# A change to a kernel

A Trainium2 kernel in raw Bass. Each change is traced through the code before it is run; then its result is given, and at the end why.

## The inputs

From the reference program:

~~~python
kernel_name = 'mk_prb_d1_jaxref_r8_9a9192'
~~~

The reference program's inputs, by name, type and shape:

~~~text
L0_attn_x: float32 [8, 1024, 128]
L0_attn_Wq: float32 [16, 128]
L0_attn_bq: float32 [16]
L0_attn_Wk: float32 [16, 128]
L0_attn_bk: float32 [16]
L0_attn_Wv: float32 [128, 128]
L0_attn_bv: float32 [128]
L0_attn_gamma: float32 [1]
L0_ffn_norm_weight: float32 [128]
L0_ffn_router_weight: float32 [16, 128]
L0_ffn_router_bias: float32 [16]
L0_ffn_fc1_weight: float32 [12, 512, 128]
L0_ffn_fc1_bias: float32 [12, 512]
L0_ffn_fc2_weight: float32 [12, 128, 512]
L0_ffn_fc2_bias: float32 [12, 128]
L0_ffn_constant_vectors: float32 [2, 128]
~~~

## The kernel

This version passes the check below. Parts that the changes do not touch are left out, as marked.

~~~python
from contextlib import ExitStack
import concourse.bass as bass
from concourse import mybir
F32 = mybir.dt.float32
BF16 = mybir.dt.bfloat16
I32 = mybir.dt.int32
ALU = mybir.AluOpType
ACT = mybir.ActivationFunctionType
AX = mybir.AxisListType
P = 128
B, M, C = 8, 1024, 128
T = B * M
NT = T // P
TB = M // P
H, DV, DQ = 8, 16, 2
HG = 4
NHG = H // HG
GT = 4
LAGS = 6
GW = GT * P
HALF = 512
QP = H * DQ
KROW = 64
HP = 32
PROWS = KROW + 3 * QP
NPROD = 3 * 3 * DQ
NROW = NPROD + 1
TILE = 64
ONES = TILE - 2
DIRS = 16
E, E_MLP, FFN = 16, 12, 512
FC = FFN // P
CAP = T * 2 // E
SLOTS = E_MLP * CAP
ST = CAP // P
SKIP = float(1 << 20)
BELOW = 1e30
EPS = 1e-5
SLOPE = 0.2
BH = 3
STORES = ((0,), (1,), (2, 3), (4, 5), (6, 7))
NG = T // P // 2
TAKEN = 1
NQ = M // HALF
PAIRS = HG // 2
NPB = NHG * NQ
UP = TB * PAIRS
NUB = NPB * UP
RING = 3
AHEAD = 2
BUFS = 4
GB = 2
EVAC = 4
TURN = 6
DENOM = 12
FINISH = 13
C_ID, C_TRI, C_KDIR, C_PDIR, C_RDIR, C_BO = 0, 128, 256, 384, 512, 640
C_DESC, C_SCALE, NCONST = 672, 688, 689
# ... lines 59 to 64 left out
    step = 2 * math.pi / DIRS
    for j in range(DIRS):
        u = np.array([math.cos(j * step), math.sin(j * step)])
        before = np.array([math.cos((j - 1) * step), math.sin((j - 1) * step)])
        after = np.array([math.cos((j + 1) * step), math.sin((j + 1) * step)])
# ... lines 70 to 83 left out
def build(nc, x, consts, w_qk, b_qk, w_vr, b_v, r_b, n_w, n_w_row, w1t, b1, w2t, b2, cvec, gamma, out):
    parts_dram = nc.dram_tensor("parts_dram", [2, NROW * H, T], BF16, kind="Internal").ap()
    disp = nc.dram_tensor("disp", [SLOTS, C], F32, kind="Internal").ap()
    eout = nc.dram_tensor("eout", [SLOTS, C], F32, kind="Internal").ap()
    with ExitStack() as ctx:
        def sb(name, shape, dt=F32):
            return ctx.enter_context(nc.sbuf_tensor(name, shape, dt))
        def sem(name):
            return ctx.enter_context(nc.semaphore(name))
# ... lines 93 to 108 left out
        onesb = sb("onesb", [P, P], BF16)
        bst = sb("bst", [P, NT, 6])
        st = sb("st", [P, 8, NT])
        (mean, var, rstd, r2, s4, s5, s6, s7) = (st[:, k, :] for k in range(8))
        y_scale, y_bias = s6, s4
        xs = sb("xs", [P, 2, GT, C])
        parts = sb("parts", [P, 2, 3, GW], BF16)
        hat1 = sb("hat1", [P, GW], BF16)
        hat = sb("hat", [P, 2, GW], BF16)
        kmax2 = sb("kmax2", [P, 2])
        kmax = sb("kmax", [P, 1])
        bok = sb("bok", [P, HP], BF16)
        ub = sb("ub", [2 * HP, GW])
        shift = sb("shift", [2 * HP, GW], BF16)
        kz = sb("kz", [P, NHG, PAIRS, M], BF16)
        q2 = sb("q2", [P, NHG, M], BF16)
        w1 = sb("w1", [P, 4 * FFN])
        vp = sb("vp", [P, NHG, TB, HG, 32])
        pr = sb("pr", [P, BUFS, HG, HALF])
        ot = sb("ot", [P, 2, HALF])
        rg = sb("rg", [P, GT, HG])
        att = sb("att", [P, 2, GT, HG, DV])
        rowones = sb("rowones", [1, M], BF16)
        ef = pr[:].rearrange("p k g m -> p (k g m)").rearrange("p (a m) -> p a m", m=M)
        xnt, v32 = (ef[:, 4 + k, :].rearrange("p (u m) -> p u m", u=2) for k in range(2))
        rem = ot
        lg = sb("lg", [P, NT, E])
        idx = sb("idx", [P, 2, NT], I32)
        idxs = sb("idxs", [P, 2, TB], I32)
        co = sb("co", [P, 5, NT])
        pflat = parts[:].rearrange("p u k m -> p (u k m)").bitcast(F32)
        rt = [ef[:, k, :] for k in range(2 * HG)]
        ex = rt[1]
        rbf = [rt[k // 2].bitcast(BF16)[:, (k % 2) * NT * E:(k % 2 + 1) * NT * E] for k in range(4 * HG)]
        oh1, oh2, rank_of, reset, cnt, incl = rbf[4:10]
        prod = rt[5], rt[6]
        small = rt[7].rearrange("p (k t) -> p k t", t=NT)
        top, total, inv, total2 = (small[:, k, :] for k in range(4))
        second = total2
        gate, rank, at, keep, tmp = (small[:, k:k + 2, :] for k in (4, 6, 8, 10, 12))
        rank_b = small[:, 14, :].bitcast(BF16).rearrange("p (k t) -> p k t", k=2)
        hs, dt_, yo = ef[:, 0:4, :], ef[:, 4, :], ef[:, 7, :]
        dd = [xs[:].rearrange("p u t c -> p (u t c)"), ef[:, 5, :]]
        b2s = pflat[:, 0:2 * C].rearrange("p (u c) -> p u c", c=C)
        g1 = xs[:].rearrange("p u (t k) c -> p u t k c", k=2)
        ps = ctx.enter_context(nc.psum_tensor("ps", [P, 8, HALF], F32))
        ps_t, ps_qk, ps_v, ps_p = ps[:, 0, :], ps[:, 1, :], ps[:, 2:4, :], ps[:, 6:8, :]
        ps_ku, ps_u = ps[:, 4, :], ps[0:2 * HP, 5, :]
        ring = [ps[:, 2 * k:2 * k + 2, :] for k in range(RING)]
        acc = [ps[:, 2 * RING + k, :] for k in range(2)]
        ps_acc = ps[:, 6:8, :]
        names = ("x_in0 x_in1 x_in2 x_in3 x_in4 x_in5 x_in6 x_in7 w_in zero_in const_rdy bns stat_d stat_a stat_rdy "
                 "xn_rdy tr_rdy xnt_rdy qk_rdy proj_rdy "
                 "v_rdy y_upd hi_rdy rem_rdy mid_rdy lo_rdy xn2_rdy v_evac lg_rdy parts_out0 parts_out1 dir_rdy ext_rdy "
                 "kmax_rdy bok_rdy hat1_rdy hat_rdy u_rdy ub_rdy shift_rdy shift_out0 shift_out1 "
                 "qz_init weighted gate_rdy row_step route max_rdy off_rdy reset_rdy r_exp cnt_rdy pos_rdy ztile init_rdy kz_init "
                 "ld0 ld1 vp_rdy s1 relu s2 exps pv acc_evac o_rdy rg_rdy att_rdy y_att "
                 "scat staged pool_step carry "
                 "ed0 ed1 etr edt fc1 gel fc2 yo_rdy yo_out gath0 gath1 comb final").split()
        S = {n: sem(n) for n in names}
        block = ctx.enter_context(nc.Block())
        DV1 = DV + 1
        NLOAD = 16 * 3 * HG
        GS = 2 * NT
        def wait_done(engine, name, count):
            if not (isinstance(count, int) and count <= 0):
                engine.wait_ge(S[name], count)
        def groups(engine, step, meanwhile={}):
            def locate(b, u):
                def at(lag):
                    before, v = (lag - u + 1) // 2, (u - lag) % 2
                    if isinstance(b, int) and not 0 <= 2 * b + u - lag < 2 * B:
                        return None
                    return b - before, v, 2 * (b - before) + v
                return at
            for n in range(LAGS):
                step(locate(n // 2, n % 2))
            with engine.Fori(LAGS // 2, B) as b:
                for u in range(2):
                    step(locate(b, u))
            for n in range(LAGS):
                step(locate(B + n // 2, n % 2))
                if n in meanwhile:
                    meanwhile[n]()
        ONE = 1
        FROM_ONE = ("gel", "yo_rdy", "yo_out")
        CO0 = 2
        def unit_of(i):
            p, n = divmod(i, UP)
            return p, p // NQ % NHG, p % NQ, n // PAIRS, n % PAIRS
        def pass_at(b, hg, qh):
            return (b * NHG + hg) * NQ + qh
        @block.sync
        def _(sp):
            for b in range(B):
                sp.dma_start(y[:, bass.ts(b, TB), :],
                             x[bass.ts(b, M), :].rearrange("(t p) c -> p t c", p=P)).then_inc(S[f"x_in{b}"], 16)
            sp.wait_ge(S["init_rdy"], 1)
            sp.wait_ge(S["ztile"], 1)
# ... lines 208 to 215 left out
            def store_parts(at):
# ... lines 217 to 226 left out
                if at(5):
                    b, u, n = at(5)
                    if u == 1:
                        sp.wait_ge(S["shift_rdy"], b + 1)
                        for v in range(2):
                            sp.dma_start(parts_dram[0, NPROD * H:NROW * H, bass.ds(b * M + v * GW, GW)],
                                         shift[HP * v:HP * v + H, :]).then_inc(S[f"shift_out{v}"], 16)
            groups(sp, store_parts)
            for u in range(2):
                sp.wait_ge(S[f"parts_out{u}"], 64 * B)
                sp.wait_ge(S[f"shift_out{u}"], 16 * B)
            sp.wait_ge(S["kz_init"], 16 * NHG * HG)
            def load_operands(b, hg):
                if b > 0:
                    sp.wait_ge(S["s2"], UP * (pass_at(b - 1, hg, NQ - 1) + 1))
                for g in range(HG):
                    h = hg * HG + g
                    tok = bass.ts(b, M)
                    krows = parts_dram[1, :, tok].rearrange("(r h) t -> h r t", h=H)[h]
                    qrows = parts_dram[0, :, tok].rearrange("(r h) t -> h r t", h=H)[h]
# ... lines 247 to 251 left out
            def store_sequence(s):
                sp.wait_ge(S["comb"], CO0 + TB // GB * (s + 1))
                sp.sem_inc(S["carry"], 1)
                sp.wait_ge(S["y_att"], NPB * (s + 1))
                sp.dma_start(out[bass.ts(s, M), :].rearrange("(t p) c -> p t c", p=P),
                             y[:, bass.ts(s, TB), :]).then_inc(S["final"], 16)
            for b in range(BH):
                for hg in range(NHG):
# ... lines 260 to 262 left out
            def load_expert(e, u):
                for dst, src in ((w1[:, (2 * u) * FFN:(2 * u + 1) * FFN], w1t[bass.ds(e, 1), :, :].rearrange("a p f -> p (a f)")),
                                 (w1[:, (2 * u + 1) * FFN:(2 * u + 2) * FFN], w2t[bass.ds(e, 1), :, :].rearrange("a p f -> p (a f)")),
                                 (b1s[:, u, :], b1[bass.ds(e, 1), :, :].rearrange("a p f -> p (a f)")),
                                 (b2s[:, u, :], b2[bass.ds(e, 1), :].partition_broadcast(P)),
                                 (dd[u], disp[bass.ds(e * CAP, CAP), :].rearrange("(p j) c -> p (j c)", p=P))):
                    sp.dma_start(dst, src).then_inc(S[f"ed{u}"], 16)
            def store_expert(e):
                sp.wait_ge(S["yo_rdy"], ONE + e + 1)
                sp.dma_start(eout[bass.ds(e * CAP, CAP), :].rearrange("(p j) c -> p (j c)", p=P),
                             yo).then_inc(S["yo_out"], 16)
# ... lines 274 to 292 left out
        def _(pool):
# ... lines 294 to 299 left out
            pool.memset(q2[:].rearrange("p a m -> p (a m)").bitcast(F32), 0.0).then_inc(S["qz_init"], 1)
            def prologue(at):
                if at(1):
                    b, u, n = at(1)
                    pool.wait_ge(S["hi_rdy"], n + 1)
                    wait_done(pool, "lo_rdy", n - 1)
                    pool.tensor_tensor(rem[0:PROWS, u, :], v32[0:PROWS, u, :], parts[0:PROWS, u, 0, :],
                                       ALU.subtract).then_inc(S["rem_rdy"], 1)
                if at(1):
                    b, u, n = at(1)
                    pool.wait_ge(S["mid_rdy"], n + 1)
                    pool.tensor_tensor(parts[0:PROWS, u, 2, :], rem[0:PROWS, u, :], parts[0:PROWS, u, 1, :],
                                       ALU.subtract).then_inc(S["lo_rdy"], 1)
            groups(pool, prologue)
            pool.wait_ge(S["zero_in"], 16 * E_MLP)
            restarts = reset.rearrange("p (e t) -> p e t", t=NT)
            pool.memset(restarts[:, :, 1:NT], 1.0)
            pool.memset(restarts[:, :, 0:1], 0.0).then_inc(S["reset_rdy"], 1)
            pool.wait_ge(S["v_evac"], 2 * B)
            pool.wait_ge(S["y_upd"], 2 * B)
            pool.wait_ge(S["xn2_rdy"], 2 * B)
            pool.wait_ge(S["zero_in"], 16 * E_MLP)
            def value_rows(b, hg):
                if b > 0:
                    pool.wait_ge(S["pv"], TB * (pass_at(b - 1, hg, NQ - 1) + 1))
                pool.tensor_copy(vp[:, hg, :, :, 0:DV1],
                                 va[:, bass.ts(b, TB), hg * HG:(hg + 1) * HG, :]).then_inc(S["vp_rdy"], 1)
            def add_attention(p):
                b, hg, qh = p // NPB, p // NQ % NHG, p % NQ
                pool.wait_ge(S["att_rdy"], p + 1)
                ys = y[:, bass.ds(b * TB + qh * GT, GT), hg * HG * DV:(hg + 1) * HG * DV]
                pool.tensor_tensor(ys, ys, att[:, p % 2, :, :, :].rearrange("p t g d -> p t (g d)"),
                                   ALU.add).then_inc(S["y_att"], 1)
            def stage(s, count):
                pool.tensor_copy(idxs[:], idx[:, :, bass.ds(s * TB, TB)]).then_inc(S["staged"], 1)
                pool.wait_ge(S["staged"], count)
                pool.sem_inc(S["carry"], 1)
            def paced(p, j, count):
                pool.wait_ge(S["exps"], UP * p + 1 + j * (UP - 3) // count)
                pool.sem_inc(S["carry"], 1)
            def share(p, first, last, total):
                n = last - first - TAKEN
                q = min(p - first, n)
                return range(q * total // n, min(q + 1, n) * total // n)
# ... lines 344 to 369 left out
            def combine(g, added):
# ... lines 371 to 380 left out
                for c in range(2):
                    pool.wait_ge(S["weighted"], 2 * g + 1 + c)
                    pool.sem_inc(S["carry"], 1)
                    pool.tensor_tensor(yt, yt, rows[:, :, c, :], ALU.add).then_inc(S["comb" if c else "weighted"], 1)
            def gather(p):
                mine = share(p, BH * NPB, B * NPB, NG)
                for j, g in enumerate(mine):
                    new = g % (TB // GB) == 0
                    if g > 0 and new:
                        combine(g - 1, max(p - 1, BH * NPB))
                    fetch(g, p, j, len(mine))
                    if g > 0 and not new:
                        combine(g - 1, max(p - 1, BH * NPB))
                    if g == NG - 1:
                        combine(g, max(p - 1, BH * NPB))
            def attention(b0, b1, move):
                for p in range(b0 * NPB, b1 * NPB):
                    b = p // NPB
                    if p % NPB == 0:
                        value_rows(b, 1)
                    if p % NPB == NQ and b + 1 < B:
                        value_rows(b + 1, 0)
                    move(p)
                    if p > b0 * NPB:
                        settle(p - 1)
                settle(b1 * NPB - 1)
            def settle(p):
                if p >= BH * NPB:
                    done = share(p + 1, BH * NPB, B * NPB, NG)
                    pool.wait_ge(S["comb"], CO0 + (NG if done.stop == NG else max(done.stop - 1, 0)))
                add_attention(p)
            value_rows(0, 0)
            count = 0
            def link(ins):
                nonlocal count
                count += 1
                ins.then_inc(S["row_step"], 1)
                pool.wait_ge(S["row_step"], count)
# ... lines 419 to 433 left out
            with pool.Fori(0, B) as b:
# ... lines 435 to 437 left out
                for k in range(3):
                    weight = co[:, 2 + k, tiles].unsqueeze(2).broadcast_to([P, TB, C])
                    what = xb if k == 0 else cv[:, k - 1, :].unsqueeze(1).broadcast_to([P, TB, C])
                    pool.tensor_tensor(xb, what, weight, ALU.mult).then_inc(S["pool_step"], 1)
                    pool.wait_ge(S["pool_step"], 7 * b + 2 * k + 1)
                    pool.sem_inc(S["carry"], 1)
                    pool.tensor_tensor(yb, yb, xb, ALU.add).then_inc(S["pool_step"], 1)
                    pool.wait_ge(S["pool_step"], 7 * b + 2 * k + 2)
                    pool.sem_inc(S["carry"], 1)
                pool.tensor_tensor(yb, yb, bvg[:].unsqueeze(1).broadcast_to([P, TB, C]), ALU.add
                                   ).then_inc(S["pool_step"], 1)
            pool.wait_ge(S["yo_out"], ONE + 16 * E_MLP)
            attention(BH, B, gather)
        @block.scalar
        def _(act):
            for dst, src in ((cst[:], consts), (wqk[:], w_qk), (bqk[0:PROWS, :], b_qk), (wvr[:], w_vr),
                             (bvg[:], b_v.partition_broadcast(P)), (rb[:], r_b.partition_broadcast(P)), (nw[:], n_w),
                             (nwr[:], n_w_row.partition_broadcast(P)), (gam[:], gamma.partition_broadcast(P)),
                             (cv[:], cvec.partition_broadcast(P))):
                act.dma_start(dst, src).then_inc(S["w_in"], 16)
            act.wait_ge(S["stat_d"], 1)
            act.activation(rstd, s4, ACT.Sqrt).then_inc(S["stat_a"], 1)
            act.wait_ge(S["stat_d"], 2)
            act.activation(r2, s5, ACT.Sqrt).then_inc(S["stat_a"], 1)
            act.wait_ge(S["init_rdy"], 1)
            act.wait_ge(S["const_rdy"], 4)
            def prologue(at):
                if at(3):
                    b, u, n = at(3)
                    act.wait_ge(S["dir_rdy"], n + 1)
                    wait_done(act, "hat_rdy", n)
                    act.activation(hat1[:], ps_p[:, 0, :], ACT.Relu).then_inc(S["hat1_rdy"], 1)
                if at(6):
                    b, u, n = at(6)
                    if u == 1:
                        act.wait_ge(S["u_rdy"], n + 1)
                        wait_done(act, "shift_rdy", b)
                        act.copy(ub[:], ps_u).then_inc(S["ub_rdy"], 1)
                if at(1):
                    b, u, n = at(1)
                    act.wait_ge(S["qk_rdy"], n + 1)
                    wait_done(act, "rem_rdy", n - 1)
                    act.activation(v32[0:PROWS, u, :], ps_qk[0:PROWS, :], ACT.Identity, bias=bqk[0:PROWS, 0:1],
                                   scale=cst[0:PROWS, C_SCALE:C_SCALE + 1]).then_inc(S["v_rdy"], 1)
                    act.wait_ge(S["v_rdy"], n + 1)
                    wait_done(act, f"parts_out{u}", 64 * b)
                    wait_done(act, "dir_rdy", n - 1)
                    act.copy(parts[0:PROWS, u, 0, :], v32[0:PROWS, u, :]).then_inc(S["hi_rdy"], 1)
                    act.wait_ge(S["proj_rdy"], n + 1)
                    for half in range(2):
                        last = act.mul(va[:, bass.ds(b * TB + u * GT + 2 * half, 2), :, 0:DV],
                                       ps_v[:, half, :].rearrange("p (t c) -> p t c", t=2)[:, :, 0:C]
                                       .rearrange("p t (h d) -> p t h d", h=H), gam[:, 0:1])
                    last.then_inc(S["v_evac"], 1)
                if at(0):
                    b, u, n = at(0)
                    act.wait_ge(S["tr_rdy"], n + 1)
                    wait_done(act, "proj_rdy", n - 1)
                    act.copy(xnt[:, u, :], ps_t).then_inc(S["xnt_rdy"], 1)
                    for t in range(GT):
                        tt = bass.ds(b * TB + u * GT + t, 1)
                        yt = y[:, tt, :].rearrange("p a c -> p (a c)")
                        last = act.activation(yt, yt, ACT.Identity, scale=y_scale[:, tt], bias=y_bias[:, tt])
                    last.then_inc(S["y_upd"], 1)
                if at(1):
                    b, u, n = at(1)
                    act.wait_ge(S["rem_rdy"], n + 1)
                    act.copy(parts[0:PROWS, u, 1, :], rem[0:PROWS, u, :]).then_inc(S["mid_rdy"], 1)
            def expert_exponentials():
                act.wait_ge(S["off_rdy"], 1)
                act.activation(gate[:, 1, :], inv, ACT.Exp).then_inc(S["r_exp"], 1)
            groups(act, prologue)
            expert_exponentials()
            act.wait_ge(S["gate_rdy"], 1)
            def evacuate(p):
                act.wait_ge(S["pv"], TB * (p + 1))
                wait_done(act, "o_rdy", p - 1)
                act.copy(ot[:, p % 2, :], acc[p % 2]).then_inc(S["acc_evac"], 1)
            def exponentials(i):
                p, hg, qh, kc, pair = unit_of(i)
                c = i // PAIRS
                act.wait_ge(S["s2"], i + 1)
                if pair == 0:
                    wait_done(act, "pv", c - BUFS + 1)
                act.activation(pr[:, c % BUFS, 2 * pair:2 * pair + 2, :], ring[i % RING], ACT.Exp, scale=SLOPE
                               ).then_inc(S["exps"], 1)
            def attention(b0, b1):
                first, end = b0 * NUB, b1 * NUB
                for i in range(first, end):
                    if i % UP == EVAC and i > first + UP:
                        evacuate(i // UP - 1)
                    if i == (BUFS - 1) * PAIRS:
                        act.wait_ge(S["route"], 1)
                    if i == BH * NUB:
                        act.wait_ge(S["yo_out"], ONE + 16 * E_MLP)
                    exponentials(i)
                evacuate(end // UP - 1)
            attention(0, BH)
            def take_turned(e):
                for half in range(2):
                    act.wait_ge(S["etr"], 2 * e + half + 1)
                    act.copy(dt_[:, half * HALF:(half + 1) * HALF], ps[:, half, :]).then_inc(S["edt"], 1)
            def expert(e, u, last):
                for n in range(2 * FC):
                    half, f = n // FC, n % FC
                    act.wait_ge(S["fc1"], 2 * FC * e + n + 1)
                    act.activation(hs[:, f, half * HALF:(half + 1) * HALF], ps[:, 2 + n % 4, :], ACT.Gelu,
                                   bias=b1s[:, u, f:f + 1]).then_inc(S["gel"], 1)
                if not last:
                    take_turned(e + 1)
# ... lines 548 to 555 left out
        def _(pe):
            pe.wait_ge(S["const_rdy"], 4)
            pe.wait_ge(S["init_rdy"], 1)
            def prologue(at):
                if at(5):
                    b, u, n = at(5)
                    pe.wait_ge(S["hat_rdy"], n + 1)
                    pe.wait_ge(S["bok_rdy"], b + 1)
                    wait_done(pe, "shift_rdy", b)
                    pe.matmul(ps_u[HP * u:HP * u + HP, :], bok[:], hat[:, u, :], start=True, stop=True,
                              tile_position=(0, HP * u)).then_inc(S["u_rdy"], 1)
                if at(1):
                    b, u, n = at(1)
                    pe.wait_ge(S["xnt_rdy"], n + 1)
                    wait_done(pe, "v_rdy", n)
                    pe.matmul(ps_qk[0:PROWS, :], wqk[:], xnt[:, u, :], start=True, stop=True).then_inc(S["qk_rdy"], 1)
                    wait_done(pe, "v_evac", n)
                    wait_done(pe, "lg_rdy", n)
                    for t in range(GT):
                        last = pe.matmul(ps_v[:, t // 2, (t % 2) * 256:(t % 2) * 256 + C + E],
                                         xnt[:, u, t * P:(t + 1) * P], wvr[:], start=True, stop=True)
                    last.then_inc(S["proj_rdy"], 1)
                if at(0):
                    b, u, n = at(0)
                    pe.wait_ge(S["xn_rdy"], n + 1)
                    wait_done(pe, "xnt_rdy", n)
                    for t in range(GT):
                        last = pe.transpose(ps_t[:, t * P:(t + 1) * P], xs[:, u, t, :], ident)
                    last.then_inc(S["tr_rdy"], 1)
                if at(2):
                    b, u, n = at(2)
                    pe.wait_ge(S["hi_rdy"], n + 1)
                    wait_done(pe, "ext_rdy", n)
                    wait_done(pe, "hat_rdy", n)
                    for o, col in ((ps_ku, C_KDIR), (ps_p[:, 0, :], C_PDIR), (ps_p[:, 1, :], C_RDIR)):
                        last = pe.matmul(o, cbf[0:PROWS, col:col + P], parts[0:PROWS, u, 0, :], start=True, stop=True)
                    last.then_inc(S["dir_rdy"], 1)
            groups(pe, prologue)
            for n, (lhs, rhs) in enumerate(((cbf[:, C_TRI:C_TRI + P], cnt), (onesb[:], incl))):
                pe.wait_ge(S["cnt_rdy"], n + 1)
                for half in range(2):
                    last = pe.matmul(ps_acc[:, half, :], lhs, rhs[:, half * HALF:(half + 1) * HALF], start=(n == 0),
                                     stop=(n == 1))
            last.then_inc(S["pos_rdy"], 1)
            def scores(i):
                p, hg, qh, kc, pair = unit_of(i)
                if i % (NQ * UP) == 0:
                    pe.wait_ge(S[f"ld{hg}"], NLOAD * (p // NPB + 1))
                wait_done(pe, "exps", i - RING + 1)
                for k in range(2):
                    r = TILE * k
                    last = pe.matmul(ring[i % RING][:, k, :], kz[r:r + ONES, hg, pair, kc * P:(kc + 1) * P],
                                     q2[r:r + ONES, hg, qh * HALF:(qh + 1) * HALF], start=True, stop=True,
                                     tile_position=(r, 0))
                last.then_inc(S["s1"], 1)
            def shifted(i):
                p, hg, qh, kc, pair = unit_of(i)
                pe.wait_ge(S["relu"], i + 1)
                for k in range(2):
                    r = TILE * k
                    last = pe.matmul(ring[i % RING][:, k, :], kz[r:r + TILE, hg, pair, kc * P:(kc + 1) * P],
                                     q2[r:r + TILE, hg, qh * HALF:(qh + 1) * HALF], start=False, stop=True,
                                     tile_position=(r, 0), skip_group_check=True)
                last.then_inc(S["s2"], 1)
            def values(c, half):
                p, kc = divmod(c, TB)
                hg = p // NQ % NHG
# ... lines 623 to 638 left out
            def turn(p, t):
                if t == 0:
                    pe.wait_ge(S["acc_evac"], p + 1)
                last = pe.transpose(acc[p % 2][:, t * P:(t + 1) * P], ot[:, p % 2, t * P:(t + 1) * P], ident)
                if t == GT - 1:
                    last.then_inc(S["o_rdy"], 1)
# ... lines 645 to 661 left out
            def turn_rows(e, u):
                pe.wait_ge(S[f"ed{u}"], 40 * (e - u) + 80)
                wait_done(pe, "edt", 2 * e)
                for half in range(2):
                    for t in range(4):
                        j = half * 4 + t
                        last = pe.transpose(ps[:, half, t * P:(t + 1) * P], dd[u][:, j * P:(j + 1) * P], ident)
                    last.then_inc(S["etr"], 1)
            def expert(e, u, last):
                pe.wait_ge(S["edt"], 2 * (e + 1))
                for n in range(2 * FC):
# ... lines 673 to 676 left out
                    pe.matmul(ps[:, 2 + n % 4, :], w1[:, 2 * u * FFN + f * P:2 * u * FFN + (f + 1) * P],
                              dt_[:, half * HALF:(half + 1) * HALF], start=True, stop=True).then_inc(S["fc1"], 1)
                pe.wait_ge(S["yo_rdy"], ONE + e)
                for half in range(2):
                    pe.wait_ge(S["gel"], ONE + 2 * FC * e + FC * (half + 1))
                    for j in range(half * ST // 2, (half + 1) * ST // 2):
                        o = ps[:, 6 + j // 4, (j % 4) * P:(j % 4 + 1) * P]
# ... lines 684 to 699 left out
        def _(dve):
            step = [0]
            stat = S["bns"]
            def link(ins):
                step[0] += 1
                ins.then_inc(stat, 1)
                dve.wait_ge(stat, step[0])
            for name in FROM_ONE:
                dve.sem_inc(S[name], ONE)
            dve.sem_inc(S["comb"], CO0)
            for b in range(B):
                dve.wait_ge(S[f"x_in{b}"], 16)
                for t in range(TB):
                    last = dve.bn_stats(bst[:, b * TB + t, :], y[:, b * TB + t, :])
            link(last)
            dve.wait_ge(S["w_in"], 16 * 10)
            dve.tensor_copy(cbf[:], cst[:, 0:C_SCALE]).then_inc(S["const_rdy"], 1)
            dve.tensor_scalar(wvr[:, C:C + E], wvr[:, C:C + E], nw[:, 0:1], None, ALU.mult
                              ).then_inc(S["const_rdy"], 1)
            dve.tensor_scalar(bqk[0:PROWS, :], bqk[0:PROWS, :], cst[0:PROWS, C_SCALE:C_SCALE + 1], None, ALU.mult
                              ).then_inc(S["const_rdy"], 1)
            dve.tensor_scalar(bvg[:], bvg[:], gam[:, 0:1], None, ALU.mult).then_inc(S["const_rdy"], 1)
            me, se, mo, so = (bst[:, :, k] for k in (1, 2, 4, 5))
            link(dve.tensor_tensor(mean, me, mo, ALU.add))
            link(dve.tensor_tensor(s6, me, mo, ALU.subtract))
            link(dve.tensor_tensor(var, se, so, ALU.add))
            link(dve.tensor_tensor(s6, s6, s6, ALU.mult))
            link(dve.tensor_scalar(mean, mean, 0.5, None, ALU.mult))
            link(dve.tensor_scalar(var, var, 1.0 / C, None, ALU.mult))
            link(dve.scalar_tensor_tensor(out=var, in0=s6, scalar=0.25, in1=var, op0=ALU.mult, op1=ALU.add))
            dve.tensor_scalar(s4, var, EPS, None, ALU.add).then_inc(S["stat_d"], 1)
            dve.wait_ge(S["stat_a"], 1)
            link(dve.reciprocal(rstd, rstd))
            dve.tensor_scalar(y_scale, rstd, 1.0, None, ALU.add).then_inc(S["stat_rdy"], 1)
            dve.scalar_tensor_tensor(out=y_bias, in0=mean, scalar=-1.0, in1=rstd, op0=ALU.mult, op1=ALU.mult
                                     ).then_inc(S["stat_rdy"], 1)
            link(dve.tensor_tensor(s7, var, rstd, ALU.mult))
            link(dve.tensor_tensor(s7, s7, rstd, ALU.mult))
            dve.tensor_scalar(s5, s7, EPS, None, ALU.add).then_inc(S["stat_d"], 1)
            dve.wait_ge(S["stat_a"], 2)
            dve.reciprocal(r2, r2).then_inc(S["stat_rdy"], 1)
            dve.wait_ge(S["stat_rdy"], 3)
            def prologue(at):
                if at(0):
                    b, u, n = at(0)
                    wait_done(dve, "tr_rdy", n - 1)
                    wait_done(dve, "xn2_rdy", n - 1)
                    for t in range(GT):
                        tt = bass.ds(b * TB + u * GT + t, 1)
                        last = dve.tensor_scalar(xs[:, u, t, :], y[:, tt, :].rearrange("p a c -> p (a c)"),
                                                 mean[:, tt], rstd[:, tt], ALU.subtract, ALU.mult)
                    last.then_inc(S["xn_rdy"], 1)
                if at(6):
                    b, u, n = at(6)
                    if u == 1:
                        dve.wait_ge(S["ub_rdy"], b + 1)
                        for v in range(2):
                            wait_done(dve, f"shift_out{v}", 16 * b)
                        dve.scalar_tensor_tensor(out=shift[:], in0=ps_u, scalar=1.0 / SLOPE, in1=ub[:],
                                                 op0=ALU.mult, op1=ALU.max).then_inc(S["shift_rdy"], 1)
                if at(3):
                    b, u, n = at(3)
                    dve.wait_ge(S["dir_rdy"], n + 1)
                    wait_done(dve, "kmax_rdy", b)
                    dve.tensor_reduce(kmax2[:, u:u + 1], ps_ku, AX.X, ALU.max).then_inc(S["ext_rdy"], 1)
                    dve.wait_ge(S["hat1_rdy"], n + 1)
                    wait_done(dve, "u_rdy", n - 1)
                    dve.scalar_tensor_tensor(out=hat[:, u, :], in0=ps_p[:, 1, :], scalar=0.0, in1=hat1[:],
                                             op0=ALU.max, op1=ALU.min).then_inc(S["hat_rdy"], 1)
                    if u == 1:
                        dve.wait_ge(S["ext_rdy"], n + 1)
                        dve.tensor_tensor(kmax[:], kmax2[:, 0:1], kmax2[:, 1:2], ALU.max).then_inc(S["kmax_rdy"], 1)
                        dve.wait_ge(S["kmax_rdy"], b + 1)
                        wait_done(dve, "u_rdy", 2 * b)
                        dve.tensor_scalar(bok[:], cbf[:, C_BO:C_BO + HP], kmax[:, 0:1], None, ALU.mult
                                          ).then_inc(S["bok_rdy"], 1)
                if at(1):
                    b, u, n = at(1)
                    tiles = bass.ds(b * TB + u * GT, GT)
                    dve.wait_ge(S["proj_rdy"], n + 1)
                    dve.wait_ge(S["v_evac"], n + 1)
                    dve.tensor_tensor(lg[:, tiles, :].rearrange("p (a t) e -> p a t e", a=2),
                                      ps_v.rearrange("p a (t c) -> p a t c", t=2)[:, :, :, C:C + E],
                                      r2[:, tiles].rearrange("p (a t) -> p a t", a=2).unsqueeze(3)
                                      .broadcast_to([P, 2, 2, E]), ALU.mult).then_inc(S["lg_rdy"], 1)
                if at(0):
                    b, u, n = at(0)
                    dve.wait_ge(S["xn_rdy"], n + 1)
                    for t in range(GT):
                        tt = bass.ds(b * TB + u * GT + t, 1)
                        last = dve.scalar_tensor_tensor(out=xn2[:, tt, :].rearrange("p a c -> p (a c)"),
                                                        in0=xs[:, u, t, :], scalar=r2[:, tt], in1=nwr[:],
                                                        op0=ALU.mult, op1=ALU.mult)
                    last.then_inc(S["xn2_rdy"], 1)
            def tiles_of(v):
                return v.rearrange("p (t e) -> p t e", e=E)
            def per_tile(v):
                return v.unsqueeze(2).broadcast_to([P, NT, E])
            onehot = oh1, oh2
            descb = cbf[:, C_DESC:C_DESC + E].unsqueeze(1).broadcast_to([P, NT, E])
            def first_of_equals(k, value, largest):
                link(dve.tensor_tensor(tiles_of(rank_of), value, per_tile(largest), ALU.is_equal))
                link(dve.tensor_tensor(tiles_of(rank_of), tiles_of(rank_of), descb, ALU.mult))
                link(dve.tensor_reduce(rank[:, k, :], tiles_of(rank_of), AX.X, ALU.max))
                link(dve.tensor_copy(rank_b[:, k, :], rank[:, k, :]))
                link(dve.tensor_tensor(tiles_of(onehot[k]), tiles_of(rank_of), per_tile(rank_b[:, k, :]), ALU.is_equal))
            def first_choice():
                dve.wait_ge(S["zero_in"], 16 * E_MLP)
                dve.wait_ge(S["lg_rdy"], 2 * B)
                link(dve.tensor_tensor(lg[:], lg[:], rb[:].unsqueeze(1).broadcast_to([P, NT, E]), ALU.add))
                dve.tensor_reduce(top, lg[:], AX.X, ALU.max).then_inc(S["max_rdy"], 1)
                dve.wait_ge(S["max_rdy"], 1)
                first_of_equals(0, lg[:], top)
            def second_value():
                link(dve.scalar_tensor_tensor(out=ex, in0=oh1, scalar=-BELOW, in1=lg[:].rearrange("p t e -> p (t e)"),
                                              op0=ALU.mult, op1=ALU.add))
                link(dve.tensor_reduce(second, tiles_of(ex), AX.X, ALU.max))
                dve.tensor_tensor(inv, second, top, ALU.subtract).then_inc(S["off_rdy"], 1)
            def second_choice():
                first_of_equals(1, tiles_of(ex), second)
            groups(dve, prologue, {0: first_choice, 2: second_value, 3: second_choice})
            dve.tensor_tensor(cnt.rearrange("p (e t) -> p e t", t=NT), oh1.rearrange("p (t e) -> p e t", e=E),
                              oh2.rearrange("p (t e) -> p e t", e=E), ALU.add).then_inc(S["cnt_rdy"], 1)
            dve.memset(gate[:, 0, :], 1.0)
            dve.wait_ge(S["cnt_rdy"], 1)
            dve.wait_ge(S["reset_rdy"], 1)
            dve.tensor_tensor_scan(incl, reset, cnt, 0.0, ALU.mult, ALU.add).then_inc(S["cnt_rdy"], 1)
            dve.wait_ge(S["pos_rdy"], 1)
            pos = ps_acc.rearrange("p a m -> p (a m)").rearrange("p (e t) -> p t e", t=NT)
            for k in range(2):
                dve.tensor_tensor(tiles_of(prod[k]), pos, tiles_of(onehot[k]), ALU.mult).then_inc(stat, 1)
                step[0] += 1
            dve.wait_ge(stat, step[0])
            for k in range(2):
                last = dve.tensor_reduce(at[:, k, :], tiles_of(prod[k]), AX.X, ALU.add)
# ... lines 835 to 841 left out
            link(dve.reciprocal(inv, total2))
            dve.tensor_tensor(gate, gate, inv.unsqueeze(1).broadcast_to([P, 2, NT]), ALU.mult).then_inc(S["gate_rdy"], 1)
            def turned(p):
                return acc[p % 2].rearrange("p (t g c) -> p t g c", g=HG, c=32)
            def denominators(p):
                dve.wait_ge(S["o_rdy"], p + 1)
                dve.reciprocal(rg[:], turned(p)[:, :, :, DV]).then_inc(S["rg_rdy"], 1)
            def finish(p):
                dve.wait_ge(S["rg_rdy"], p + 1)
                wait_done(dve, "y_att", p - 1)
                dve.tensor_tensor(att[:, p % 2, :, :, :], turned(p)[:, :, :, 0:DV],
                                  rg[:].unsqueeze(3).broadcast_to([P, GT, HG, DV]), ALU.mult
                                  ).then_inc(S["att_rdy"], 1)
            def attention(b0, b1):
                first, end = b0 * NUB, b1 * NUB
                for i in range(first, end):
# ... lines 858 to 863 left out
                    s = ring[i % RING]
                    dve.tensor_scalar(s, s, 0.0, 1.0 / SLOPE - 1.0, ALU.max, ALU.mult).then_inc(S["relu"], 1)
                denominators(end // UP - 1)
                finish(end // UP - 1)
# ... lines 868 to 878 left out
_INS = ("x", "consts", "w_qk", "b_qk", "w_vr", "b_v", "r_b", "n_w", "n_w_row", "w1t", "b1", "w2t", "b2", "cvec",
        "gamma")
def layouts(i):
# ... lines 882 to 884 left out
    rows = {}
    for n, width in (("W", C), ("b", 1)):
        r = np.zeros((PROWS, width), np.float32)
        r[0:3 * QP] = np.tile(q[n], (3, 1))
        r[KROW:] = np.tile(k[n], (3, 1))
        rows[n] = r
# ... lines 891 to 907 left out
def kernel(**inputs):
# ... lines 909 to 914 left out
    for name in _INS:
        v = np.ascontiguousarray(laid[name])
        arrays[f"in_{name}"] = v
        args.append(nc.dram_tensor(f"in_{name}", v.shape, mybir.dt.from_np(v.dtype), kind="ExternalInput").ap())
    out = nc.dram_tensor("out", [T, C], F32, kind="ExternalOutput").ap()
# ... lines 920 to 923 left out
~~~

## The check

Each version is built for the chip and then run in the instruction-level simulator with its race detector on. The run must end, and the outputs must be finite and agree with the reference within bounds. A version can fail by a data race, a semaphore race, a deadlock, NaN or inf, wrong values, a read of memory that it has not written, or a refusal by the build. The simulator fills memory that was never written with NaN and refuses most reads of bytes that still belong to an earlier tile. The race detector takes semaphore waits and drains, with what follows from them, as order. Queue order serves between TensorE's matmuls and transposes, except in the row-tile case below; on another engine it does not order a compute instruction's write after an earlier compute instruction's read, whatever the distance. It also counts as data races, when nothing orders them, two engines on one PSUM bank and 32-partition quadrant, reads included; two matmuls from different row tiles of one tiling mode into one bank and quadrant; and two Pool instructions in which different Q7 cores both read or both write the same 16 partitions, the cores being counted from each operand's start partition. A wait on an engine's compute instruction covers its earlier compute instructions. Most reads of SBUF or PSUM bytes last written under another tensor's name are refused, padding included.

## Change 1, to the kernel above

~~~diff
--- before.py
+++ after.py
@@ -118,8 +118,8 @@
         kmax2 = sb("kmax2", [P, 2])
         kmax = sb("kmax", [P, 1])
         bok = sb("bok", [P, HP], BF16)
-        ub = sb("ub", [2 * HP, GW])
-        shift = sb("shift", [2 * HP, GW], BF16)
+        ub = sb("ub", [P, GW])
+        shift = sb("shift", [P, GW], BF16)
         kz = sb("kz", [P, NHG, PAIRS, M], BF16)
         q2 = sb("q2", [P, NHG, M], BF16)
         w1 = sb("w1", [P, 4 * FFN])
@@ -153,7 +153,7 @@
         g1 = xs[:].rearrange("p u (t k) c -> p u t k c", k=2)
         ps = ctx.enter_context(nc.psum_tensor("ps", [P, 8, HALF], F32))
         ps_t, ps_qk, ps_v, ps_p = ps[:, 0, :], ps[:, 1, :], ps[:, 2:4, :], ps[:, 6:8, :]
-        ps_ku, ps_u = ps[:, 4, :], ps[0:2 * HP, 5, :]
+        ps_ku, ps_u = ps[:, 4, :], ps[:, 5, :]
         ring = [ps[:, 2 * k:2 * k + 2, :] for k in range(RING)]
         acc = [ps[:, 2 * RING + k, :] for k in range(2)]
         ps_acc = ps[:, 6:8, :]
@@ -173,23 +173,18 @@
         def wait_done(engine, name, count):
             if not (isinstance(count, int) and count <= 0):
                 engine.wait_ge(S[name], count)
-        def groups(engine, step, meanwhile={}):
-            def locate(b, u):
+        def groups(step, meanwhile={}):
+            def locate(n):
                 def at(lag):
-                    before, v = (lag - u + 1) // 2, (u - lag) % 2
-                    if isinstance(b, int) and not 0 <= 2 * b + u - lag < 2 * B:
-                        return None
-                    return b - before, v, 2 * (b - before) + v
+                    m = n - lag
+                    return (m // 2, m % 2, m) if 0 <= m < 2 * B else None
                 return at
-            for n in range(LAGS):
-                step(locate(n // 2, n % 2))
-            with engine.Fori(LAGS // 2, B) as b:
-                for u in range(2):
-                    step(locate(b, u))
-            for n in range(LAGS):
-                step(locate(B + n // 2, n % 2))
+            for n in range(2 * B + LAGS):
+                step(locate(n))
                 if n in meanwhile:
                     meanwhile[n]()
+        def shift_rows(b):
+            return slice(2 * HP * (b % 2), 2 * HP * (b % 2) + 2 * HP)
         ONE = 1
         FROM_ONE = ("gel", "yo_rdy", "yo_out")
         CO0 = 2
@@ -230,8 +225,8 @@
                         sp.wait_ge(S["shift_rdy"], b + 1)
                         for v in range(2):
                             sp.dma_start(parts_dram[0, NPROD * H:NROW * H, bass.ds(b * M + v * GW, GW)],
-                                         shift[HP * v:HP * v + H, :]).then_inc(S[f"shift_out{v}"], 16)
-            groups(sp, store_parts)
+                                         shift[2 * HP * (b % 2) + HP * v:2 * HP * (b % 2) + HP * v + H, :]).then_inc(S[f"shift_out{v}"], 16)
+            groups(store_parts)
             for u in range(2):
                 sp.wait_ge(S[f"parts_out{u}"], 64 * B)
                 sp.wait_ge(S[f"shift_out{u}"], 16 * B)
@@ -310,13 +305,13 @@
                     pool.wait_ge(S["mid_rdy"], n + 1)
                     pool.tensor_tensor(parts[0:PROWS, u, 2, :], rem[0:PROWS, u, :], parts[0:PROWS, u, 1, :],
                                        ALU.subtract).then_inc(S["lo_rdy"], 1)
-            groups(pool, prologue)
+            groups(prologue)
             pool.wait_ge(S["zero_in"], 16 * E_MLP)
             restarts = reset.rearrange("p (e t) -> p e t", t=NT)
             pool.memset(restarts[:, :, 1:NT], 1.0)
             pool.memset(restarts[:, :, 0:1], 0.0).then_inc(S["reset_rdy"], 1)
             pool.wait_ge(S["v_evac"], 2 * B)
-            pool.wait_ge(S["y_upd"], 2 * B)
+            pool.wait_ge(S["y_upd"], B)
             pool.wait_ge(S["xn2_rdy"], 2 * B)
             pool.wait_ge(S["zero_in"], 16 * E_MLP)
             def value_rows(b, hg):
@@ -455,10 +450,12 @@
                              (nwr[:], n_w_row.partition_broadcast(P)), (gam[:], gamma.partition_broadcast(P)),
                              (cv[:], cvec.partition_broadcast(P))):
                 act.dma_start(dst, src).then_inc(S["w_in"], 16)
-            act.wait_ge(S["stat_d"], 1)
-            act.activation(rstd, s4, ACT.Sqrt).then_inc(S["stat_a"], 1)
-            act.wait_ge(S["stat_d"], 2)
-            act.activation(r2, s5, ACT.Sqrt).then_inc(S["stat_a"], 1)
+            def root(k, to, of):
+                half = slice(k // 2 * NT // 2, (k // 2 + 1) * NT // 2)
+                act.wait_ge(S["stat_d"], k + 1)
+                act.activation(to[:, half], of[:, half], ACT.Sqrt).then_inc(S["stat_a"], 1)
+            root(0, rstd, s4)
+            root(1, r2, s5)
             act.wait_ge(S["init_rdy"], 1)
             act.wait_ge(S["const_rdy"], 4)
             def prologue(at):
@@ -471,8 +468,8 @@
                     b, u, n = at(6)
                     if u == 1:
                         act.wait_ge(S["u_rdy"], n + 1)
-                        wait_done(act, "shift_rdy", b)
-                        act.copy(ub[:], ps_u).then_inc(S["ub_rdy"], 1)
+                        wait_done(act, "shift_rdy", b - 1)
+                        act.copy(ub[shift_rows(b), :], ps_u[shift_rows(b), :]).then_inc(S["ub_rdy"], 1)
                 if at(1):
                     b, u, n = at(1)
                     act.wait_ge(S["qk_rdy"], n + 1)
@@ -494,11 +491,6 @@
                     act.wait_ge(S["tr_rdy"], n + 1)
                     wait_done(act, "proj_rdy", n - 1)
                     act.copy(xnt[:, u, :], ps_t).then_inc(S["xnt_rdy"], 1)
-                    for t in range(GT):
-                        tt = bass.ds(b * TB + u * GT + t, 1)
-                        yt = y[:, tt, :].rearrange("p a c -> p (a c)")
-                        last = act.activation(yt, yt, ACT.Identity, scale=y_scale[:, tt], bias=y_bias[:, tt])
-                    last.then_inc(S["y_upd"], 1)
                 if at(1):
                     b, u, n = at(1)
                     act.wait_ge(S["rem_rdy"], n + 1)
@@ -506,8 +498,16 @@
             def expert_exponentials():
                 act.wait_ge(S["off_rdy"], 1)
                 act.activation(gate[:, 1, :], inv, ACT.Exp).then_inc(S["r_exp"], 1)
-            groups(act, prologue)
-            expert_exponentials()
+            def residual(b):
+                for t in range(b * TB, (b + 1) * TB):
+                    last = act.activation(y[:, t, :], y[:, t, :], ACT.Identity, scale=y_scale[:, t:t + 1],
+                                          bias=y_bias[:, t:t + 1])
+                last.then_inc(S["y_upd"], 1)
+            groups(prologue, {B // 2 - 1: lambda: root(2, rstd, s4), B // 2: lambda: root(3, r2, s5)})
+            for b in range(B):
+                residual(b)
+                if b == B - 3:
+                    expert_exponentials()
             act.wait_ge(S["gate_rdy"], 1)
             def evacuate(p):
                 act.wait_ge(S["pv"], TB * (p + 1))
@@ -561,9 +561,10 @@
                     b, u, n = at(5)
                     pe.wait_ge(S["hat_rdy"], n + 1)
                     pe.wait_ge(S["bok_rdy"], b + 1)
-                    wait_done(pe, "shift_rdy", b)
-                    pe.matmul(ps_u[HP * u:HP * u + HP, :], bok[:], hat[:, u, :], start=True, stop=True,
-                              tile_position=(0, HP * u)).then_inc(S["u_rdy"], 1)
+                    wait_done(pe, "shift_rdy", b - 1)
+                    r = 2 * HP * (b % 2) + HP * u
+                    pe.matmul(ps_u[r:r + HP, :], bok[:], hat[:, u, :], start=True, stop=True,
+                              tile_position=(0, r)).then_inc(S["u_rdy"], 1)
                 if at(1):
                     b, u, n = at(1)
                     pe.wait_ge(S["xnt_rdy"], n + 1)
@@ -590,7 +591,7 @@
                     for o, col in ((ps_ku, C_KDIR), (ps_p[:, 0, :], C_PDIR), (ps_p[:, 1, :], C_RDIR)):
                         last = pe.matmul(o, cbf[0:PROWS, col:col + P], parts[0:PROWS, u, 0, :], start=True, stop=True)
                     last.then_inc(S["dir_rdy"], 1)
-            groups(pe, prologue)
+            groups(prologue)
             for n, (lhs, rhs) in enumerate(((cbf[:, C_TRI:C_TRI + P], cnt), (onesb[:], incl))):
                 pe.wait_ge(S["cnt_rdy"], n + 1)
                 for half in range(2):
@@ -707,11 +708,44 @@
             for name in FROM_ONE:
                 dve.sem_inc(S[name], ONE)
             dve.sem_inc(S["comb"], CO0)
-            for b in range(B):
+            def row_stats(b):
                 dve.wait_ge(S[f"x_in{b}"], 16)
                 for t in range(TB):
                     last = dve.bn_stats(bst[:, b * TB + t, :], y[:, b * TB + t, :])
-            link(last)
+                last.then_inc(stat, 1)
+                step[0] += 1
+            def part(v, k):
+                return v[:, k * NT // 2:(k + 1) * NT // 2]
+            def variance(k):
+                dve.wait_ge(stat, step[0])
+                me, se, mo, so = (part(bst[:, :, f], k) for f in (1, 2, 4, 5))
+                mk, vk, tk = (part(v, k) for v in (mean, var, s6))
+                link(dve.tensor_tensor(mk, me, mo, ALU.add))
+                link(dve.tensor_tensor(tk, me, mo, ALU.subtract))
+                link(dve.tensor_tensor(vk, se, so, ALU.add))
+                link(dve.tensor_tensor(tk, tk, tk, ALU.mult))
+                link(dve.tensor_scalar(mk, mk, 0.5, None, ALU.mult))
+                link(dve.tensor_scalar(vk, vk, 1.0 / C, None, ALU.mult))
+                link(dve.scalar_tensor_tensor(out=vk, in0=tk, scalar=0.25, in1=vk, op0=ALU.mult, op1=ALU.add))
+                dve.tensor_scalar(part(s4, k), vk, EPS, None, ALU.add).then_inc(S["stat_d"], 1)
+            def first_norm(k):
+                dve.wait_ge(S["stat_a"], 2 * k + 1)
+                rk, vk, tk = (part(v, k) for v in (rstd, var, s7))
+                link(dve.reciprocal(rk, rk))
+                dve.tensor_scalar(part(y_scale, k), rk, 1.0, None, ALU.add).then_inc(S["stat_rdy"], 1)
+                dve.scalar_tensor_tensor(out=part(y_bias, k), in0=part(mean, k), scalar=-1.0, in1=rk, op0=ALU.mult,
+                                         op1=ALU.mult).then_inc(S["stat_rdy"], 1)
+                link(dve.tensor_tensor(tk, vk, rk, ALU.mult))
+                link(dve.tensor_tensor(tk, tk, rk, ALU.mult))
+                dve.tensor_scalar(part(s5, k), tk, EPS, None, ALU.add).then_inc(S["stat_d"], 1)
+            def second_norm(k):
+                dve.wait_ge(S["stat_a"], 2 * k + 2)
+                dve.reciprocal(part(r2, k), part(r2, k)).then_inc(S["stat_rdy"], 1)
+                dve.wait_ge(S["stat_rdy"], 3 * (k + 1))
+            for b in range(B // 2):
+                row_stats(b)
+            variance(0)
+            first_norm(0)
             dve.wait_ge(S["w_in"], 16 * 10)
             dve.tensor_copy(cbf[:], cst[:, 0:C_SCALE]).then_inc(S["const_rdy"], 1)
             dve.tensor_scalar(wvr[:, C:C + E], wvr[:, C:C + E], nw[:, 0:1], None, ALU.mult
@@ -719,26 +753,7 @@
             dve.tensor_scalar(bqk[0:PROWS, :], bqk[0:PROWS, :], cst[0:PROWS, C_SCALE:C_SCALE + 1], None, ALU.mult
                               ).then_inc(S["const_rdy"], 1)
             dve.tensor_scalar(bvg[:], bvg[:], gam[:, 0:1], None, ALU.mult).then_inc(S["const_rdy"], 1)
-            me, se, mo, so = (bst[:, :, k] for k in (1, 2, 4, 5))
-            link(dve.tensor_tensor(mean, me, mo, ALU.add))
-            link(dve.tensor_tensor(s6, me, mo, ALU.subtract))
-            link(dve.tensor_tensor(var, se, so, ALU.add))
-            link(dve.tensor_tensor(s6, s6, s6, ALU.mult))
-            link(dve.tensor_scalar(mean, mean, 0.5, None, ALU.mult))
-            link(dve.tensor_scalar(var, var, 1.0 / C, None, ALU.mult))
-            link(dve.scalar_tensor_tensor(out=var, in0=s6, scalar=0.25, in1=var, op0=ALU.mult, op1=ALU.add))
-            dve.tensor_scalar(s4, var, EPS, None, ALU.add).then_inc(S["stat_d"], 1)
-            dve.wait_ge(S["stat_a"], 1)
-            link(dve.reciprocal(rstd, rstd))
-            dve.tensor_scalar(y_scale, rstd, 1.0, None, ALU.add).then_inc(S["stat_rdy"], 1)
-            dve.scalar_tensor_tensor(out=y_bias, in0=mean, scalar=-1.0, in1=rstd, op0=ALU.mult, op1=ALU.mult
-                                     ).then_inc(S["stat_rdy"], 1)
-            link(dve.tensor_tensor(s7, var, rstd, ALU.mult))
-            link(dve.tensor_tensor(s7, s7, rstd, ALU.mult))
-            dve.tensor_scalar(s5, s7, EPS, None, ALU.add).then_inc(S["stat_d"], 1)
-            dve.wait_ge(S["stat_a"], 2)
-            dve.reciprocal(r2, r2).then_inc(S["stat_rdy"], 1)
-            dve.wait_ge(S["stat_rdy"], 3)
+            second_norm(0)
             def prologue(at):
                 if at(0):
                     b, u, n = at(0)
@@ -754,8 +769,9 @@
                     if u == 1:
                         dve.wait_ge(S["ub_rdy"], b + 1)
                         for v in range(2):
-                            wait_done(dve, f"shift_out{v}", 16 * b)
-                        dve.scalar_tensor_tensor(out=shift[:], in0=ps_u, scalar=1.0 / SLOPE, in1=ub[:],
+                            wait_done(dve, f"shift_out{v}", 16 * (b - 1))
+                        rows = shift_rows(b)
+                        dve.scalar_tensor_tensor(out=shift[rows, :], in0=ps_u[rows, :], scalar=1.0 / SLOPE, in1=ub[rows, :],
                                                  op0=ALU.mult, op1=ALU.max).then_inc(S["shift_rdy"], 1)
                 if at(3):
                     b, u, n = at(3)
@@ -817,7 +833,15 @@
                 dve.tensor_tensor(inv, second, top, ALU.subtract).then_inc(S["off_rdy"], 1)
             def second_choice():
                 first_of_equals(1, tiles_of(ex), second)
-            groups(dve, prologue, {0: first_choice, 2: second_value, 3: second_choice})
+            def later_rows(n):
+                def work():
+                    row_stats(B // 2 + n)
+                    if n == B // 2 - 1:
+                        variance(1)
+                return work
+            groups(prologue, {**{n: later_rows(n) for n in range(B // 2)},
+                              B // 2: lambda: first_norm(1), B // 2 + 1: lambda: second_norm(1),
+                              2 * B: first_choice, 2 * B + 2: second_value, 2 * B + 3: second_choice})
             dve.tensor_tensor(cnt.rearrange("p (e t) -> p e t", t=NT), oh1.rearrange("p (t e) -> p e t", e=E),
                               oh2.rearrange("p (t e) -> p e t", e=E), ALU.add).then_inc(S["cnt_rdy"], 1)
             dve.memset(gate[:, 0, :], 1.0)
~~~

### Trace

1. The hunks in order.
 - `ub`, `shift`: 64 to 128 partitions, `GW` = 512 columns each.
 - `ps_u`: all 128 partitions of bank 5.
 - `groups`: fully unrolled over n = 0..21; the engine argument is gone; `shift_rows(b)` gives rows 0–63 or 64–127.
 - SP: shift stores read from the half of b's parity, still on `shift_out{v}`.
 - Pool: `y_upd` wait goes from 16 to B = 8.
 - ACT: `root(k)` on halves of `NT`; `shift_rdy` wait relaxed to b-1; residual moved out of the prologue into eight `residual(b)` calls; `expert_exponentials` after b = 5.
 - PE: `ps_u` rows r = 64(b%2)+32u; `shift_rdy` wait b-1.
 - DVE: statistics split in two halves, the second placed inside the groups; `shift_out{v}` wait goes from 16b to 16(b-1); routing steps renumbered to 16, 18 and 19.

2. Space. Per-partition bytes of `ub` (2048) and `shift` (1024) do not change, because the allocator reserves them on all partitions whatever the row count. No sum is needed.

3. `groups`. `m = n - lag`, returned for 0 ≤ m < 16. At n = 0 only lag 0 is live; at n = 10 all lags are live; at n = 21 only lag 6 gives m = 15. That covers the same pairs as the old prologue, loop and drain. The drain's indices 0, 2, 3 become 16, 18, 19, matching `2 * B`, `2 * B + 2` and `2 * B + 3`.

4. Half statistics. Do the counts meet? `stat_d` reaches 1 in `variance(0)`, 2 in `first_norm(0)`, 3 in `variance(1)` and 4 in `first_norm(1)`. `root(k)` waits for k+1 and raises `stat_a` to k+1. `first_norm(k)` waits 2k+1 and `second_norm(k)` waits 2k+2. The halves are columns 0–31 and 32–63 of `NT` = 64. `stat_rdy` reaches 3, then 6. Every count is met exactly.

5. Is there a cycle between ACT and DVE? ACT calls `root(2)` after its step 3 and needs DVE's `variance(1)`, after DVE's step 3. DVE's step 3 needs `hat1_rdy` 1 and `v_evac` 3, both posted in ACT's step 3 before the root. DVE's `first_norm(1)` after step 4 needs `stat_a` 3, posted before ACT's step 4. `root(3)` after ACT's step 4 needs `stat_d` 4, posted there. `second_norm(1)` then follows DVE's step 5. No cycle appears in these lines.

6. Is the second half used too soon? DVE first reads `mean` and `rstd` of tile 32 at n = 8 (b = 4); `second_norm(1)` runs after n = 5. `row_stats(7)` runs after n = 3 and `variance(1)` begins with `dve.wait_ge(stat, step[0])`. Aliases: `y_bias` is `s4`, overwritten only after `dve.wait_ge(S["stat_a"], 2 * k + 1)`, so ACT's read precedes it. `y_scale` is `s6`, whose last scratch read is linked. Both close.

7. Residual. ACT rewrites `y` after `groups(prologue, ...)`, having waited for `tr_rdy` 16 in `at(0)`. PE raised that after `xn_rdy` 16, which covers DVE's reads of `y`, the earlier `bn_stats` reads and the writes of scale and bias. Pool needs every update: eight calls make `y_upd` 8, so `B` is the full total. `expert_exponentials` waits for `off_rdy`, which DVE posts at n = 18 without needing any residual.

8. PSUM bank 5. The PE outputs start at 0, 32, 64 and 96, and the Trainium skill's TensorE page allows column tiles at these starts. With b+1 writing quadrants 2–3 while b is read in quadrants 0–1, the quadrants differ. Reuse by b must follow the reads for b-2: `wait_done(pe, "shift_rdy", b - 1)` is exactly b-2's increment, and DVE's operation follows `ub_rdy` and hence the ACT copy. For `ub`, `wait_done(act, "shift_rdy", b - 1)` covers the previous reader of the same half. DVE's operands all start on partition 0 or on 64, with a single SBUF tensor. This is sound.

9. Reuse of `shift`. DVE writes half b%2 after `wait_done(dve, f"shift_out{v}", 16 * (b - 1))`. For b = 0 and b = 1 the wait is skipped; for b = 2 it asks for 16; for b = 7 it asks for 96. The reader to be finished is the store of b-2, whose cumulative total is 16(b-1). Does that value identify that store?

10. Run the stores of v = 0. SP waits `shift_rdy` 1 and issues store 0, +16 on `shift_out0`. DVE writes half 1 for b = 1 with no `shift_out` wait and raises `shift_rdy` to 2. SP then issues store 1, again +16 on `shift_out0`. Nothing printed makes SP or DVE wait for store 0 before this point. DVE at b = 2 waits for 16 when stores 0 and 1 can both have been issued on `shift_out0`.

11. Does queue order separate them? Both go through the SP queue, but the skill's DMA page says completion is not FIFO per issuing engine, and that two DMAs in flight on one semaphore can fill a count between them before the earlier has landed. An 8-row store can use k ≤ 8 engines, so the sequencer posts at least 8 immediately. Stores 0 and 1 can therefore make 16 from those early increments.

12. Does another wait close it? The previous code asked for 16b before producing row group b, leaving at most one store per `shift_out{v}` outstanding. Here the semaphore index v names the token half, not the parity, so stores of both buffers share it. ACT's `parts_out{u}` wait counts the stores of `parts`, not the shift stores. SP's total wait `16 * B` comes only after all groups. Some `store_parts` lines are left out; the verdict does not assume a wait there. The same ambiguity recurs for b = 3 through 7.

13. Consequence. DVE's wait for 16 can be met by increments of different DMAs. The wait itself is the first thing at fault, and it is ambiguous without any value going wrong.

14. Weighing: the split statistics, the moved residual and the bank 5 halves all hold. The forecast is a semaphore race on `shift_out0`/`shift_out1` at DVE's wait for b = 2, ahead of any data race on `shift`. The remaining doubt is an unprinted wait or a detector that orders stores of one queue.

Verdict before the run: it fails with a semaphore race (chance of passing: 14 in 100).

### Result

The version failed with a semaphore race.

~~~text
SemaphoreRace: DVE (I-11437) waits for semaphore $140 shift_out0 >= 16, which can be met by SP (I-119) (incremented it to 16) and also by SP (I-132) (incremented it to 32): on hardware the wait may pass after either.
~~~

## Trying a fix

Steps 10 to 12 found it: DVE (I-11437) is the b = 2 wait; SP I-119 and I-132 are stores 0 and 1 on `shift_out0`. A repair needs semaphores named by buffer parity; with two stores per batch, the wait becomes 32 * (b // 2).

~~~diff
--- before.py
+++ after.py
@@ -226,5 +226,5 @@
                         for v in range(2):
                             sp.dma_start(parts_dram[0, NPROD * H:NROW * H, bass.ds(b * M + v * GW, GW)],
-                                         shift[2 * HP * (b % 2) + HP * v:2 * HP * (b % 2) + HP * v + H, :]).then_inc(S[f"shift_out{v}"], 16)
+                                         shift[2 * HP * (b % 2) + HP * v:2 * HP * (b % 2) + HP * v + H, :]).then_inc(S[f"shift_out{b % 2}"], 16)
             groups(store_parts)
             for u in range(2):
@@ -769,6 +769,5 @@
                     if u == 1:
                         dve.wait_ge(S["ub_rdy"], b + 1)
-                        for v in range(2):
-                            wait_done(dve, f"shift_out{v}", 16 * (b - 1))
+                        wait_done(dve, f"shift_out{b % 2}", 32 * (b // 2))
                         rows = shift_rows(b)
                         dve.scalar_tensor_tensor(out=shift[rows, :], in0=ps_u[rows, :], scalar=1.0 / SLOPE, in1=ub[rows, :],
~~~

At b = 2 DVE waits for 32 on `shift_out0`, which only both stores of batch 0 supply; batch 2's stores follow `shift_rdy` 3, hence that wait. Batch 1 counts on `shift_out1`. Each semaphore ends at 4 * 32 = 128, so SP's final `16 * B` stays right. No semaphore or byte is added. The risk is a second fault in the unrolled prologue or the moved residual, hidden until now; the trace found none. Chance of passing: 85 in 100.

The patched version passed the check.

The run confirms that `32 * (b // 2)` on the semaphore of one parity identifies both stores of b-2, and that no second fault shows; the patched version was not run on a chip. The patch cures the fault and gives up nothing of the change: the stores of b-1 may still be in flight. "A repair needs semaphores named by buffer parity" is too strong: keeping `shift_out{v}` with the removed line's `16 * b` also identifies the stores, at the cost of that overlap.

## Why change 1 failed

A wait for a count identifies a DMA when no increment left uncounted can stand in for one of its own. That follows from how DMAs finish: the Trainium skill's DMA page says that two in flight on one semaphore can fill a count before the earlier has landed. Before the change, the wait for `16 * b` covered every store issued so far. A chip can be harmed too: DVE could overwrite rows still being read. Corruption on a chip was not run.

The trace in hindsight. The forecast was right. Steps 9 to 12 decided it: step 9 found the wait for 16, and step 10 the two stores on `shift_out0`. The result settles the doubt in step 14 about "a detector that orders stores of one queue": it does not order these two. Step 12 noted left-out lines of `store_parts`; no wait there prevented the report. The patched version passed, which agrees with step 14 that the split statistics, the moved residual and the bank 5 halves hold.

To carry over. When a buffer is split by parity and a wait is relaxed by one turn, check whether the DMAs of both parities still increment the same semaphore; if two can be in flight, an intermediate multiple of 16 does not identify the earlier one.
